# A change to a kernel

A Trainium2 kernel in raw Bass. Each change is traced through the code before it is run; then its result is given, and at the end why.

## The kernel

This version passes the check below. Parts that the changes do not touch are left out, as marked.

~~~python
from contextlib import ExitStack
import concourse.bass as bass
from concourse import mybir
F32 = mybir.dt.float32
BF16 = mybir.dt.bfloat16
F16 = mybir.dt.float16
U32 = mybir.dt.uint32
I32 = mybir.dt.int32
ALU = mybir.AluOpType
ACT = mybir.ActivationFunctionType
AX_X = mybir.AxisListType.X
P = 128
EPS = 1e-5
LOG_TINY = -87.33654
BIG = 4096.0
def xattn_moe_kernel(nc, x, ctx_in, Wq, bq, Wk, bk, Wv, bv, gate_w, gate_b, w1, b1, w2, b2, out):
    B, SQ, D = x.shape
    SKV = ctx_in.shape[1]
    E, _, H = w1.shape
    N = B * SQ
    I = SQ // P
    T = B * I
    S = E - 1
    J = S + T
    C = H // P
    SCALE = 1.0 / float(D) ** 0.5
    EXT = D + E
    ROW = EXT + 2
    FAR = 2048
    LOG_I, LOG_T, LOG_SQ = (n.bit_length() - 1 for n in (I, T, SQ))
# ... lines 31 to 33 left out
    rows_dram = nc.dram_tensor("token_rows", [N, ROW], F32).ap()
    with ExitStack() as ctx:
        def sb(name, shape, dt=F32):
            return ctx.enter_context(nc.sbuf_tensor(name, shape, dt))
        def sem(name):
            return ctx.enter_context(nc.semaphore(name))
        bank = [ctx.enter_context(nc.psum_tensor(f"bank{i}", [P, 512], F32)) for i in range(8)]
        x_sb, xg = sb("x_sb", [P, B, I, D]), sb("xg", [P, B, I, E])
        ctx_sb = sb("ctx_sb", [SKV, B, D])
        wq_sb, wk_sb, wv_sb = sb("wq_sb", [P, D]), sb("wk_sb", [P, D]), sb("wv_sb", [P, D])
        bq_sb, bk_sb, bv_col = sb("bq_sb", [P, 1]), sb("bk_sb", [P, 1]), sb("bv_col", [P, 1])
        bq_wide = sb("bq_wide", [P, P])
        bv_wide = sb("bv_wide", [SKV, EXT])
        gw_sb, gb_sb = sb("gw_sb", [P, E]), sb("gb_sb", [P, E])
        w1_sb = sb("w1_sb", [P, E, H])
# ... lines 49 to 51 left out
        b1_more, b2_more = sb("b1_more", [P, T, C]), sb("b2_more", [P, T, D])
        ident = sb("ident", [P, P])
        centre = sb("centre", [P, P])
        before = sb("before", [P, P], BF16)
# ... lines 56 to 64 left out
        minus_e = sb("minus_e", [P, E + 1])
        warm = sb("warm", [1, 1])
        ctxT, wqT = sb("ctxT", [P, B, SKV]), sb("wqT", [P, P])
        kT = sb("kT", [P, B, SKV])
        score_w = sb("score_w", [P, B, SKV + E])
        bqk = sb("bqk", [P, B, SKV + E])
        vT, v_sb = sb("vT", [P, B, SKV]), sb("v_sb", [SKV, B, EXT])
        stats, mv, varp, rstd = sb("stats", [P, T, 6]), sb("mv", [P, T, 2]), sb("varp", [P, T]), sb("rstd", [P, T])
        std = sb("std", [P, T])
        xT, s_sb = sb("xT", [P, B, I, P]), sb("s_sb", [P, B, I, SKV + E])
        p_sb, pn_sb = sb("p_sb", [P, B, I, SKV]), sb("pn_sb", [P, B, I, SKV])
        nsmax, ssum, sinv = (sb(n, [P, B, I]) for n in ("nsmax", "ssum", "sinv"))
        pT = sb("pT", [SKV, B, I, P])
        rows = sb("rows", [P, B, I, ROW])
        stats2, varp2, rstd2 = sb("stats2", [P, T, 6]), sb("varp2", [P, T]), sb("rstd2", [P, T])
        zr = sb("zr", [P, T, E])
        z, zd, ez = sb("z", [P, T, E]), sb("zd", [P, T, E]), sb("ez", [P, T, E])
        top, top_at = sb("top", [P, T, 8]), sb("top_at", [P, T, 8], U32)
        second, pick = sb("second", [P, T]), sb("pick", [P, T])
# ... lines 84 to 115 left out
        y_sb = sb("y_sb", [P, J, D])
        x_loaded = [sem(f"x_loaded{b}") for b in range(B)]
        ctx_loaded, wq_loaded, wk_loaded, wv_loaded = (sem(n) for n in (
            "ctx_loaded", "wq_loaded", "wk_loaded", "wv_loaded"))
        bk_loaded, gate_loaded, experts_loaded, b1_loaded = (sem(n) for n in (
            "bk_loaded", "gate_loaded", "experts_loaded", "b1_loaded"))
        bq_wide_ready, bqk_ps = sem("bq_wide_ready"), sem("bqk_ps")
        bq_loaded, gw_loaded, bv_col_loaded = sem("bq_loaded"), sem("gw_loaded"), sem("bv_col_loaded")
        b2_loaded = sem("b2_loaded")
        expert0_loaded = sem("expert0_loaded")
        pool_chain, dve_chain = sem("pool_chain"), sem("dve_chain")
        ident_ready, consts_ready, centre_ready, ones_bf_ready, bv_pad_ready, warm_ready = (sem(n) for n in (
            "ident_ready", "consts_ready", "centre_ready", "ones_bf_ready", "bv_pad_ready", "warm_ready"))
# ... lines 129 to 133 left out
        xT_ps, xT_ready = sem("xT_ps"), sem("xT_ready")
        b1T_ps, b1T_ready = sem("b1T_ps"), sem("b1T_ready")
        s_ps, max_ready, p_ready, pT_ps, pT_ready = (sem(n) for n in (
            "s_ps", "max_ready", "p_ready", "pT_ps", "pT_ready"))
        pn_ready, x1_ps, stats_ready = sem("pn_ready"), sem("x1_ps"), sem("stats_ready")
        xg_ready, x1_ready, zd_ready, ez_ready = (sem(n) for n in ("xg_ready", "x1_ready", "zd_ready", "ez_ready"))
        pick_ready, weight_ready, esum_ready = sem("pick_ready"), sem("weight_ready"), sem("esum_ready")
# ... lines 141 to 166 left out
        pT_bank, xT_bank = s_bank, [[bank[6], bank[7]], [bank[4], bank[5]]]
        def s_tile(b, i):
            return s_bank[b][i // 2][:, i % 2 * (SKV + E):(i % 2 + 1) * (SKV + E)]
        def x1_tile(b, i):
            return bank[4 + 2 * b + i // 2][:, (i % 2) * EXT:(i % 2 + 1) * EXT]
        def w1_of(j, c):
            return (w1_sb[:, j + 1] if j < S else w1_more[:, j - S])[:, c * P:(c + 1) * P]
        def w2_of(j, c):
            return w2_sb[:, j + 1, c, :] if j < S else w2_more[:, j - S, c, :]
        def b1_of(j, c):
            return b1T[:, j + 1, c:c + 1] if j < S else b1_more[:, j - S, c:c + 1]
        def b2_of(j):
            return b2_wide[:, j + 1, :] if j < S else b2_more[:, j - S, :]
        xsT_bank = [bank[6], bank[0]]
        act_h_bank, dve_h_bank = [bank[4], bank[2]], [bank[5], bank[3]]
        y_bank = [bank[7], bank[1]]
        HALF = C // 2
        home_bank = bank[1][:, 0:D + 1]
        own_slot, own_slot_scale = bank[3][:, 0:S], bank[6][:, 0:3 * S].rearrange("p (k j) -> p k j", k=3)
        late_slot = bank[3][:, P:P + 5 * T].rearrange("p (k j) -> p k j", k=5)
        WARM_START, WARM_CTX, WARM_ROUTER, WARM_PART, WARM_RANK, WARM_HOME, WARM_TURN = 23, 3, 40, 3, 17, 8, 5
        block = ctx.enter_context(nc.Block())
        @block.sync
        def _(sp):
            sp.dma_start(x_sb[:, 0], x_dram[0]).then_inc(x_loaded[0], 16)
            sp.dma_start(x_sb[:, 1], x_dram[1]).then_inc(x_loaded[1], 16)
            sp.dma_start(bk_sb[:, :], bk.rearrange("(d a) -> d a", a=1)).then_inc(bk_loaded, 16)
            sp.dma_start(bq_sb[:, :], bq.rearrange("(d a) -> d a", a=1)).then_inc(bq_loaded, 16)
            sp.dma_start(gw_sb[:, :], gate_w).then_inc(gw_loaded, 16)
            sp.dma_start(bv_col[:, :], bv.rearrange("(d a) -> d a", a=1)).then_inc(bv_col_loaded, 16)
            sp.dma_start(bv_wide[:, 0:D], bv.rearrange("(a d) -> a d", a=1).to_broadcast([SKV, D])).then_inc(bv_wide_loaded, 16)
            sp.dma_start(gb_sb[:, :], gate_b.rearrange("(a e) -> a e", a=1).to_broadcast([P, E])).then_inc(gate_loaded, 16)
            sp.dma_start(b1_sb[:, :], b1.rearrange("e (c q) -> (e c) q", q=P)).then_inc(b1_loaded, 16)
            for lo_e, hi_e in ((1, E // 2), (E // 2, E)):
                sp.dma_start(w1_sb[:, lo_e:hi_e], w1[lo_e:hi_e].rearrange("e d h -> d e h")).then_inc(experts_loaded, 16)
                for e in range(lo_e, hi_e):
                    sp.dma_start(w2_sb[:, e], w2[e].rearrange("(c p) d -> p c d", p=P)).then_inc(experts_loaded, 16)
            sp.dma_start(b2_wide[:, :, :], b2.rearrange("e d -> (e d)").rearrange("(a f) -> a f", a=1)
                         .to_broadcast([P, E * D])).then_inc(b2_loaded, 16)
            sp.wait_ge(rows_stored, 16 * B)
            sp.dma_start(w1_sb[:, 0], w1[0]).then_inc(expert0_loaded, 16)
            sp.dma_start(w2_sb[:, 0], w2[0].rearrange("(c p) d -> p c d", p=P)).then_inc(expert0_loaded, 16)
            sp.wait_ge(table_ready, 1)
            tiles = sp.value_load(table[0:1, T:T + 1], min_val=T, max_val=J)
            def copy_expert(k):
                e = sp.value_load(table[0:1, k:k + 1], min_val=0, max_val=E - 1)
                sp.dma_start(w1_more[:, k, :], w1_sb[:, bass.ds(e, 1), :].rearrange("p a h -> p (a h)")).then_inc(
                    w1_copied[k], 16)
                sp.dma_start(b1_more[:, k, :], b1T[:, bass.ds(e, 1), :].rearrange("p a c -> p (a c)")).then_inc(b_copied[k], 16)
                sp.dma_start(b2_more[:, k, :], b2_wide[:, bass.ds(e, 1), :].rearrange("p a d -> p (a d)")).then_inc(b_copied[k], 16)
                sp.dma_start(w2_more[:, k], w2_sb[:, bass.ds(e, 1)].rearrange("p a c d -> p (a c) d")).then_inc(w2_copied[k], 16)
            sp.wait_ge(experts_loaded, 16 * (2 + S))
            sp.wait_ge(expert0_loaded, 32)
            sp.wait_ge(b2_loaded, 16)
            sp.wait_ge(b1T_ready, 1)
            sp.wait_ge(gathered[1], 16)
            copy_expert(0)
            with ExitStack() as more:
                for j in range(T, J):
                    more.enter_context(sp.If(tiles > j))
                    copy_expert(j - S)
            sp.wait_ge(gathered[T], 16)
            sp.wait_ge(trial_done, 16)
            sp.wait_ge(y_stored, 16 * T)
            with ExitStack() as more:
                for j in range(T, J):
                    more.enter_context(sp.If(tiles > j))
                    sp.wait_ge(late_stored[j - T], 16)
        @block.gpsimd
        def _(pool):
            made = [0]
            def step(ins):
                made[0] += 1
                ins.then_inc(pool_chain, 1)
            step(pool.memset(ident[:, :], 0.0))
            pool.memset(ones_bf[:, :], 1.0).then_inc(ones_bf_ready, 1)
            pool.wait_ge(pool_chain, 1)
            pool.affine_select(out=ident[:, :], in_=ident[:, :], compare_op=ALU.not_equal, fill=1.0, base=0,
                               pattern=[[-1, P]], channel_multiplier=1).then_inc(ident_ready, 1)
            step(pool.memset(centre[:, :], -1.0 / D))
            pool.wait_ge(pool_chain, made[0])
            pool.affine_select(out=centre[:, :], in_=centre[:, :], compare_op=ALU.not_equal, fill=1.0 - 1.0 / D, base=0,
                               pattern=[[-1, P]], channel_multiplier=1).then_inc(centre_ready, 1)
            pool.memset(neg_ident[:, :], 0.0).then_inc(neg_ident_ready, 1)
            pool.wait_ge(neg_ident_ready, 1)
            pool.affine_select(out=neg_ident[:, :], in_=neg_ident[:, :], compare_op=ALU.not_equal, fill=-1.0, base=0,
                               pattern=[[-1, P]], channel_multiplier=1).then_inc(neg_ident_ready, 1)
            pool.memset(bv_wide[:, D:], 0.0).then_inc(bv_pad_ready, 1)
            step(pool.memset(before[:, :], 1.0))
            step(pool.memset(half[:, :], -0.5))
            step(pool.memset(skip0[:, :, 1:], 0.0))
            step(pool.memset(skip0[:, :, 0:1], float(P)))
            pool.wait_ge(pool_chain, made[0])
            def inverse_root(src, dst, b, at):
                pool.wait_ge(var_ready, at)
                t = slice(b * I, (b + 1) * I)
                pool.tensor_tensor(dst[:, t], src[:, t], half[:, :], ALU.pow).then_inc(rstd_ready, 1)
            inverse_root(varp, rstd, 0, 1)
            pool.wait_ge(bq_loaded, 16)
            pool.tensor_copy(bq_wide[:, :], bq_sb[:, 0:1].to_broadcast([P, P])).then_inc(bq_wide_ready, 1)
            inverse_root(varp, rstd, 1, 2)
            pool.iota(lo_iota[:, :], pattern=[[1, P]], base=-FAR, channel_multiplier=0,
                      allow_small_or_imprecise_dtypes=True).then_inc(lo_iota_ready, 1)
            step(pool.affine_select(out=before[:, :], in_=before[:, :], compare_op=ALU.is_gt, fill=0.0, base=0,
                                    pattern=[[1, P]], channel_multiplier=-1))
            pool.wait_ge(pool_chain, made[0])
            pool.affine_select(out=before[:, :], in_=before[:, :], compare_op=ALU.not_equal, fill=-float(FAR), base=0,
                               pattern=[[1, P]], channel_multiplier=-1)
# ... lines 275 to 277 left out
            for at, pattern, base, step_p in (
                    (e_iota[:, :], [[1, E]], 0, 0),
                    (j_iota[:, :], [[1, T]], S, 0), (j_less_e[:, :, :], [[1, T], [-1, E]], S - 1, 0), (thr[:, :], [[P, T]], P, 0)):
                pool.iota(at, pattern=pattern, base=base, channel_multiplier=step_p, allow_small_or_imprecise_dtypes=True)
            for b in range(B):
                ts = slice(b * I, (b + 1) * I)
                for at, step_i, base, step_p in ((token[:, ts], 1, b * SQ + 1, I), (token_part[:, ts, 0], 0, b * SQ, I),
                                                 (token_part[:, ts, 1], 1, 1, 0)):
                    last = pool.iota(at, pattern=[[step_i, I]], base=base, channel_multiplier=step_p,
                                     allow_small_or_imprecise_dtypes=True)
            last.then_inc(consts_ready, 1)
            pool.wait_ge(rstd_ready, B)
            step(pool.tensor_tensor(std[:, :], varp[:, :], rstd[:, :], ALU.mult))
            pool.wait_ge(pool_chain, made[0])
            for b in range(B):
                pool.wait_ge(max_ready, 2 * (b + 1))
                pool.tensor_tensor(xg[:, b], s_sb[:, b, :, SKV:], std[:, b * I:(b + 1) * I].unsqueeze(2).to_broadcast([P, I, E]),
                                   ALU.mult).then_inc(xg_ready, 1)
            step(pool.iota(trial_row[:, :], pattern=[[1, 1]], base=0, channel_multiplier=1))
            pool.wait_ge(pool_chain, made[0])
            pool.indirect_dma_start(trial[:, :], None, x.rearrange("b s d -> (b s) d"),
                                    bass.IndirectOffsetOnAxis(trial_row[:, 0:1], 0)).then_inc(trial_done, 16)
            for b in range(B):
                inverse_root(varp2, rstd2, b, B + b + 1)
            def split(value, parts, spare):
                step(pool.tensor_copy(parts[:, :, 0], value))
                pool.wait_ge(pool_chain, made[0])
                step(pool.tensor_tensor(parts[:, :, 1], value, parts[:, :, 0], ALU.subtract))
                step(pool.tensor_tensor(spare[:, :], value, parts[:, :, 0], ALU.subtract))
                pool.wait_ge(pool_chain, made[0])
                return pool.tensor_tensor(parts[:, :, 2], spare[:, :], parts[:, :, 1], ALU.subtract)
            split(rows[:, :, :, EXT].rearrange("p b i -> p (b i)"), x_part[:, :, :, D], mean_rest).then_inc(mean_parts_ready, 1)
            for b in range(B):
                ts = slice(b * I, (b + 1) * I)
# ... lines 312 to 315 left out
            for b in range(B):
                ts = slice(b * I, (b + 1) * I)
                pool.tensor_tensor(chosen_token[:, ts, :], chosen[:, ts, 1:], token[:, ts].unsqueeze(2).to_broadcast([P, I, S]),
                                   ALU.mult).then_inc(chosen_token_ready, 1)
            pool.wait_ge(weight_ready, 1)
            step(pool.tensor_tensor(weighted[:, :], weight[:, :], rstd2[:, :], ALU.mult))
            pool.wait_ge(pool_chain, made[0])
            pool.wait_ge(esum_ready, 1)
            pool.tensor_tensor(scale[:, :], weighted[:, :], inv_esum[:, :], ALU.mult).then_inc(scale_ready, 1)
            pool.wait_ge(scale_ready, 1)
            split(scale[:, :], scale_part, rest).then_inc(parts_ready, 1)
            def gather(j):
                pool.indirect_dma_start(gat[:, j, :], None, rows_dram,
                                        bass.IndirectOffsetOnAxis(src_row[:, j:j + 1], 0)).then_inc(gathered[j], 16)
            def scatter(j):
                pool.wait_ge(y_ready, j + 1)
                pool.indirect_dma_start(out_dram, bass.IndirectOffsetOnAxis(dst_row[:, j:j + 1], 0), y_sb[:, j, :], None,
                                        bounds_check=N - 1, oob_is_err=False).then_inc(
                                            y_stored if j < T else late_stored[j - T], 16)
            pool.wait_ge(rows_stored, 16 * B)
# ... lines 336 to 355 left out
        def _(act):
# ... lines 357 to 361 left out
            act.activation(warm[:, :], warm[:, :], ACT.Exp)
            def evict_pairs(b, h, to, banks, rows_n, done, ready):
                act.wait_ge(done, 2 * b + h + 1)
                act.copy(to[:, b, 2 * h:2 * h + 2], banks[b][h][0:rows_n, 0:2 * P]
                         .rearrange("p (i q) -> p i q", i=2)).then_inc(ready, 1)
            def evict_xT(b, h):
                evict_pairs(b, h, xT, xT_bank, P, xT_ps, xT_ready)
            evict_xT(0, 0)
            act.wait_ge(ctxT_ps, 1)
            act.copy(ctxT[:, :, :], bank[0][:, 0:B * SKV].rearrange("p (b s) -> p b s", b=B)).then_inc(ctxT_ready, 1)
            evict_xT(0, 1)
            act.wait_ge(kT_ps, 1)
            act.wait_ge(bk_loaded, 16)
            act.activation(kT[:, :, :], bank[2][:, 0:B * SKV].rearrange("p (b s) -> p b s", b=B), ACT.Identity,
                           bias=bk_sb[:, 0:1]).then_inc(kT_ready, 1)
            act.wait_ge(wqT_ps, 1)
            act.copy(wqT[:, :], bank[1][:, 0:P]).then_inc(wqT_ready, 1)
            evict_xT(1, 0)
            act.wait_ge(sw_ps, 1)
            act.mul(score_w[:, :, 0:SKV], bank[3][:, 0:B * SKV].rearrange("p (b s) -> p b s", b=B), SCALE).then_inc(
                score_w_ready, 1)
            evict_xT(1, 1)
            act.wait_ge(vT_ps, 1)
            act.wait_ge(bv_col_loaded, 16)
            act.activation(vT[:, :, :], bank[7][:, 0:B * SKV].rearrange("p (b s) -> p b s", b=B), ACT.Identity,
                           bias=bv_col[:, 0:1]).then_inc(vT_ready, 1)
            def spread_slots(h):
                act.wait_ge(lo_iota_ready, 1)
                act.copy(slot_iota[:, h:h + 1, :, :], lo_iota[:, :].unsqueeze(1).unsqueeze(3).to_broadcast([P, 1, P, 2])).then_inc(
                    slot_iota_ready, 1)
            def exp_scores(b, h):
                act.wait_ge(max_ready, 2 * b + h + 1)
                for i in (2 * h, 2 * h + 1):
                    act.activation(p_sb[:, b, i], s_sb[:, b, i, 0:SKV], ACT.Exp, bias=nsmax[:, b, i:i + 1],
                                   accum_out=ssum[:, b, i:i + 1]).then_inc(p_ready, 1)
            for b in range(B):
                for h in range(I // 2):
                    exp_scores(b, h)
            for h in range(I // 2):
                evict_pairs(0, h, pT, pT_bank, SKV, pT_ps, pT_ready)
            spread_slots(0)
            for h in range(I // 2):
                evict_pairs(1, h, pT, pT_bank, SKV, pT_ps, pT_ready)
            for k in range(2 * B):
                act.wait_ge(stats_ready, k + 1)
                act.copy(rows[:, k // 2, k % 2 * 2:k % 2 * 2 + 2, 0:EXT],
                         bank[4 + k][:, 0:2 * EXT].rearrange("p (i d) -> p i d", i=2)).then_inc(x1_ready, 1)
                if k < 2:
                    spread_slots(k + 1)
# ... lines 411 to 418 left out
            def keep_part(k, part):
                return act.copy(x_part[:, 2 * k:2 * k + 2, part, 0:D],
                                bank[4 + k][:, 0:2 * EXT].rearrange("p (i d) -> p i d", i=2)[:, :, 0:D])
# ... lines 422 to 431 left out
            def copy_xsT(j):
                act.wait_ge(xsT_ps, j + 1)
                act.copy(xsT[:, j % 2], xsT_bank[j % 2][:, 0:P]).then_inc(xsT_ready, 1)
            def relu_half(j):
                if j >= S:
                    act.wait_ge(b_copied[j - S], 32)
                act.wait_ge(act_h_ps, j + 1)
                for c in range(HALF):
                    act.activation(hT[:, j % 2, c], act_h_bank[j % 2][:, c * P:(c + 1) * P], ACT.Relu,
                                   bias=b1_of(j, c)).then_inc(act_h_ready, 1)
# ... lines 442 to 464 left out
        def _(dve):
            made = [0]
            def step(ins):
                made[0] += 1
                ins.then_inc(dve_chain, 1)
                return made[0]
            def settled(at=None):
                dve.wait_ge(dve_chain, made[0] if at is None else at)
            def over_e(a, n=E):
                return a.unsqueeze(2).to_broadcast([a.shape[0], a.shape[1], n])
            def over_t(a, n=T):
                return a.unsqueeze(1).to_broadcast([a.shape[0], n, a.shape[1]])
            def over_slots(a):
                return a[:, :].rearrange("p (h u) -> p h u", u=2).unsqueeze(2).to_broadcast([P, T // 2, P, 2])
            dve.memset(warm[:, :], 0.0).then_inc(warm_ready, 1)
            step(dve.memset(bqk[:, :, SKV:], 0.0))
            def x_stats(b):
                dve.wait_ge(x_loaded[b], 16)
                for i in range(I):
                    last = step(dve.bn_stats(stats[:, b * I + i, :], x_sb[:, b, i]))
                return last
            def x_variance(b, last):
                for i in range(I):
                    settled(last - I + 1 + i)
                    at = step(dve.bn_aggr(mv[:, b * I + i, :], stats[:, b * I + i, :]))
                settled(at)
                t = slice(b * I, (b + 1) * I)
                dve.tensor_scalar(varp[:, t], mv[:, t, 1], EPS, None, ALU.add).then_inc(var_ready, 1)
            x_variance(0, x_stats(0))
            x_variance(1, x_stats(1))
            dve.wait_ge(gwc_ps, 1)
            dve.tensor_copy(score_w[:, :, SKV:], over_t(bank[0][:, 0:E], B)).then_inc(gwc_ready, 1)
            dve.wait_ge(bqk_ps, 1)
            bqk_at = step(dve.tensor_scalar(bqk[:, :, 0:SKV], bank[6][:, 0:B * SKV].rearrange("p (b s) -> p b s", b=B), SCALE, None,
                                            ALU.mult))
            settled(bqk_at)
            def final_scores(b, i):
                dve.wait_ge(s_ps, 2 * b + i // 2 + 1)
                dve.wait_ge(rstd_ready, b + 1)
                t = b * I + i
                return step(dve.scalar_tensor_tensor(out=s_sb[:, b, i], in0=s_tile(b, i), scalar=rstd[:, t:t + 1],
                                                     in1=bqk[:, b], op0=ALU.mult, op1=ALU.add))
            def maxima(b, h, at):
                settled(at)
                dve.tensor_reduce(nsmax[:, b, 2 * h:2 * h + 2], s_sb[:, b, 2 * h:2 * h + 2, 0:SKV], AX_X, ALU.max,
                                  negate=True).then_inc(max_ready, 1)
            def softmax(b):
                dve.wait_ge(p_ready, I * (b + 1))
                step(dve.reciprocal(sinv[:, b], ssum[:, b]))
                settled()
                dve.tensor_tensor(pn_sb[:, b], p_sb[:, b], over_e(sinv[:, b], SKV), ALU.mult).then_inc(pn_ready, 1)
            final_scores(0, 0)
            maxima(0, 0, final_scores(0, 1))
            final_scores(0, 2)
            at = final_scores(0, 3)
            final_scores(1, 0)
            maxima(0, 1, at)
            at = final_scores(1, 1)
            final_scores(1, 2)
            maxima(1, 0, at)
            maxima(1, 1, final_scores(1, 3))
            softmax(0)
            dve.wait_ge(v_ps, 1)
            dve.wait_ge(bv_wide_loaded, 16)
            dve.wait_ge(bv_pad_ready, 1)
            dve.tensor_tensor(v_sb[:, :, :], bank[2][0:SKV, 0:B * EXT].rearrange("p (b d) -> p b d", b=B),
                              over_t(bv_wide[:, :], B), ALU.add).then_inc(v_ready, 1)
            softmax(1)
            def first_stats(k):
                t = 2 * k
                dve.wait_ge(x1_ps, k + 1)
                dve.bn_stats(stats2[:, t, :], x1_tile(t // I, t % I)[:, 0:D])
            def second_stats(k):
                t = 2 * k + 1
                dve.bn_stats(stats2[:, t, :], x1_tile(t // I, t % I)[:, 0:D]).then_inc(stats_ready, 1)
            def pair_mean(k):
                dve.wait_ge(stats_ready, k + 1)
                for t in (2 * k, 2 * k + 1):
                    at = step(dve.bn_aggr(rows[:, t // I, t % I, EXT:], stats2[:, t, :]))
                return at
            def batch_variance(b, means_at):
                settled(means_at)
                ts = slice(b * I, (b + 1) * I)
                dve.tensor_scalar(varp2[:, ts], rows[:, b, :, EXT + 1], EPS, None, ALU.add).then_inc(var_ready, 1)
            for k in range(2):
                first_stats(k)
# ... lines 551 to 561 left out
            def normalized_logits(b):
                dve.wait_ge(x1_ready, 2 * (b + 1))
                dve.wait_ge(rstd_ready, B + b + 1)
                ts = slice(b * I, (b + 1) * I)
                return step(dve.tensor_tensor(zr[:, ts, :], rows[:, b, :, D:EXT], over_e(rstd2[:, ts], E), ALU.mult))
            def logits(b, zr_at):
                ts = slice(b * I, (b + 1) * I)
                settled(zr_at)
                return step(dve.tensor_tensor(z[:, ts, :], zr[:, ts, :], over_t(gb_sb[:, :], I), ALU.add))
            def best_of(b, z_at):
                settled(z_at)
                for t in range(b * I, (b + 1) * I):
                    dve.max(top[:, t, :], z[:, t, :]).then_inc(top_ready, 1)
            def indices(t):
                dve.wait_ge(top_ready, t + 1)
                return step(dve.max_index(top_at[:, t, :], top[:, t, :], z[:, t, :]))
# ... lines 578 to 596 left out
            dve.tensor_tensor(chosen[:, 0:T, :], over_t(e_iota[:, :]), over_e(pick[:, :]),
                              ALU.is_equal).then_inc(chosen_ready, 1)
            dve.tensor_scalar(chosen_first[:, :], pick[:, :], 1.0, None, ALU.is_equal).then_inc(chosen_first_ready, 1)
            first_at = step(dve.tensor_tensor(first_best[:, :], second[:, :], top_at[:, :, 0], ALU.is_le))
            dve.wait_ge(ez_ready, 1)
# ... lines 602 to 615 left out
            def home_hots(half):
                at = slice(half * T // 4, (half + 1) * T // 4)
                dve.tensor_tensor(home_hot[:, at], own_hot[:, at], chosen_first[:, half * T // 2:(half + 1) * T // 2].rearrange(
                    "p (h u) -> p h u", u=2).unsqueeze(2).to_broadcast([P, T // 4, P, 2]), ALU.mult).then_inc(home_hot_ready, 1)
            home_hots(0)
            dve.wait_ge(own_ps, 1)
# ... lines 622 to 624 left out
            dve.tensor_tensor(own_scale[:, :, :, :], chosen[:, 0:T, 1:].unsqueeze(2).to_broadcast([P, T, 3, S]),
                              scale_part[:, :, :].unsqueeze(3).to_broadcast([P, T, 3, S]), ALU.mult).then_inc(own_scale_ready, 1)
            rtok_at = step(dve.tensor_scalar(rtok[:, :], rank16[:, :], float(FAR), None, ALU.add))
            dve.tensor_scalar(own_tile[:, :], pick[:, :], -1.0, None, ALU.add).then_inc(own_tile_ready, 1)
            settled(rtok_at)
            hi_at = step(dve.tensor_single_scalar(hi[:, :], rtok[:, :], P.bit_length() - 1, ALU.arith_shift_right))
# ... lines 631 to 646 left out
            def home_rows():
                dve.wait_ge(home_ps, 1)
                settled(own_sum_at)
                dve.tensor_scalar(xs[:, 0], home_bank[:, 0:D], home_bank[:, D:D + 1], slot_scale[:, 0:1], ALU.subtract,
                                  ALU.mult).then_inc(xs_ready, 1)
            def late_hot_rows(moved_at):
                settled(moved_at)
                tile_at = step(dve.tensor_tensor(tile_of[:, :], from_own[:, :], moved[:, :], ALU.add))
                dve.tensor_tensor(late_hot[:, :, :, :], slot_iota[:, :, :, :], over_slots(lo16), ALU.is_equal)
                settled(tile_at)
                return step(dve.tensor_tensor(hit[:, :, :], over_e(tile_of[:, :], T), over_t(j_iota[:, :]), ALU.is_equal))
            def late_hits(hit_at):
                settled(hit_at)
                dve.tensor_tensor(hit_part[:, :, :, :], hit[:, :, :].unsqueeze(2).to_broadcast([P, T, 5, T]),
                                  token_part[:, :, :].unsqueeze(3).to_broadcast([P, T, 5, T]), ALU.mult).then_inc(hit_ready, 1)
            def late_rows():
                dve.wait_ge(late_ps, 1)
                row_at = step(dve.tensor_reduce(late_row[:, :], late_slot[:, 0:2].rearrange("p k j -> p j k"), AX_X, ALU.add))
                step(dve.tensor_reduce(slot_scale[:, S:], late_slot[:, 2:].rearrange("p k j -> p j k"), AX_X,
                                       ALU.add))
                settled(row_at)
                dve.tensor_scalar(src_row[:, S:], late_row[:, :], -1.0, 0.0, ALU.add, ALU.max).then_inc(late_src_ready, 1)
            def late_goals():
                empty_at = step(dve.tensor_scalar(empty[:, S:], late_row[:, :], 0.0, BIG, ALU.is_equal, ALU.mult))
                settled(empty_at)
                dve.scalar_tensor_tensor(out=dst_row[:, S:], in0=late_row[:, :], scalar=-1.0, in1=empty[:, S:],
                                         op0=ALU.add, op1=ALU.add).then_inc(dst_ready, 1)
            def late_table():
                step(dve.tensor_tensor(cmpj[:, :, :], over_t(first[0:1, 1:]), j_less_e[:, :, :], ALU.is_le))
                tiles_at = step(dve.tensor_scalar(table[:, T:T + 1], first[0:1, E:E + 1], float(E), None, ALU.add))
                settled(tiles_at - 1)
                expert_at = step(dve.tensor_reduce(expert_f[:, :], cmpj[:, :, :], AX_X, ALU.add))
                settled(expert_at)
                dve.tensor_scalar(table[:, 0:T], expert_f[:, :], float(E - 1), None, ALU.min).then_inc(table_ready, 1)
            def scale_rows(j):
                dve.wait_ge(gathered[j], 16)
                dve.tensor_scalar(xs[:, j % 2], gat[:, j, 0:D], gat[:, j, EXT:EXT + 1], slot_scale[:, j:j + 1], ALU.subtract,
                                  ALU.mult).then_inc(xs_ready, 1)
            def relu_half(j):
                if j >= S:
                    dve.wait_ge(b_copied[j - S], 32)
                if j == 0:
                    dve.wait_ge(b1T_ready, 1)
                dve.wait_ge(dve_h_ps, j + 1)
                for c in range(HALF, C):
                    dve.tensor_scalar(hT[:, j % 2, c], dve_h_bank[j % 2][:, (c - HALF) * P:(c - HALF + 1) * P],
                                      b1_of(j, c), 0.0, ALU.add, ALU.max).then_inc(dve_h_ready, 1)
            def add_b2(j):
                if j >= S:
                    dve.wait_ge(b_copied[j - S], 32)
                if j >= 2:
                    dve.wait_ge(y_ready, j - 1)
                dve.tensor_tensor(xb2[:, j % 2], home_bank[:, 0:D] if j == 0 else gat[:, j, 0:D], b2_of(j), ALU.add).then_inc(xb2_ready, 1)
            def add_residual(j):
                dve.wait_ge(xb2_ready, j + 1)
                dve.wait_ge(y_ps, j + 1)
                dve.tensor_tensor(y_sb[:, j, :], y_bank[j % 2][:, 0:D], xb2[:, j % 2], ALU.add).then_inc(y_ready, 1)
            tiles = None
            def read_tiles():
                nonlocal tiles
                dve.wait_ge(table_ready, 1)
                tiles = dve.value_load(table[0:1, T:T + 1], min_val=T, max_val=J)
# ... lines 709 to 744 left out
            def finish(j):
                add_b2(j - 1)
                add_residual(j - 2)
                add_b2(j)
                add_residual(j - 1)
                relu_half(j)
                add_residual(j)
# ... lines 752 to 763 left out
        def _(pe):
            def keep_warm(n, to):
                for _ in range(n):
                    pe.matmul(to[:, 0:P], ones_bf[:, :], ones_bf[:, :], start=True, stop=True)
            pe.wait_ge(ones_bf_ready, 1)
            keep_warm(WARM_START, bank[5])
            pe.wait_ge(ident_ready, 1)
            def transpose_x(b, h):
                pe.wait_ge(x_loaded[b], 16)
                for i in (2 * h, 2 * h + 1):
                    ins = pe.transpose(xT_bank[b][h][:, i % 2 * P:(i % 2 + 1) * P], x_sb[:, b, i], ident[:, :])
                ins.then_inc(xT_ps, 1)
            transpose_x(0, 0)
            pe.wait_ge(ctx_loaded, 16)
            for b in range(B):
                ins = pe.transpose(bank[0][:, b * SKV:(b + 1) * SKV], ctx_sb[:, b, :], ident[0:SKV, 0:SKV])
            ins.then_inc(ctxT_ps, 1)
            transpose_x(0, 1)
            keep_warm(WARM_CTX, bank[5])
            pe.wait_ge(wk_loaded, 16)
            pe.wait_ge(ctxT_ready, 1)
            ctxT_all = ctxT[:, :, :].rearrange("p b s -> p (b s)")
            kT_all = kT[:, :, :].rearrange("p b s -> p (b s)")
            pe.matmul(bank[2][:, 0:B * SKV], wk_sb[:, :], ctxT_all, start=True, stop=True).then_inc(kT_ps, 1)
            pe.wait_ge(centre_ready, 1)
            pe.wait_ge(wq_loaded, 16)
            pe.matmul(bank[1][:, 0:P], wq_sb[:, :], centre[:, :], start=True, stop=True).then_inc(wqT_ps, 1)
            transpose_x(1, 0)
            transpose_x(1, 1)
            pe.wait_ge(kT_ready, 1)
            pe.wait_ge(wqT_ready, 1)
            pe.matmul(bank[3][:, 0:B * SKV], wqT[:, :], kT_all, start=True, stop=True).then_inc(sw_ps, 1)
            pe.wait_ge(gw_loaded, 16)
            pe.matmul(bank[0][:, 0:E], centre[:, :], gw_sb[:, :], start=True, stop=True).then_inc(gwc_ps, 1)
            pe.wait_ge(bq_wide_ready, 1)
            pe.matmul(bank[6][:, 0:B * SKV], bq_wide[:, :], kT_all, start=True, stop=True).then_inc(bqk_ps, 1)
            def score_pair(b, h):
                pe.wait_ge(xT_ready, 2 * b + h + 1)
                for i in (2 * h, 2 * h + 1):
                    ins = pe.matmul(s_tile(b, i), xT[:, b, i], score_w[:, b], start=True, stop=True)
                ins.then_inc(s_ps, 1)
            v_bank = bank[2]
            def values(b):
                pe.matmul(v_bank[0:SKV, b * EXT:b * EXT + D], ctxT[:, b, :], wv_sb[:, :], start=True, stop=True)
            pe.wait_ge(score_w_ready, 1)
            pe.wait_ge(gwc_ready, 1)
            score_pair(0, 0)
            pe.wait_ge(wv_loaded, 16)
            pe.matmul(bank[7][:, 0:B * SKV], wv_sb[:, :], ctxT_all, start=True, stop=True).then_inc(vT_ps, 1)
            score_pair(0, 1)
            score_pair(1, 0)
            score_pair(1, 1)
            def add_x(b):
                for i in range(I):
                    pe.matmul(x1_tile(b, i)[:, 0:D], xT[:, b, i], ident[:, :], is_transpose=True, start=i % 2 == 0,
                              stop=False, skip_group_check=True)
            def add_gates(b):
                pe.wait_ge(xg_ready, b + 1)
                for h in range(I // 2):
                    pe.matmul(bank[4 + 2 * b + h][:, 0:2 * EXT].rearrange("p (i d) -> p i d", i=2)[:, :, D:], ident[:, :],
                              xg[:, b, 2 * h:2 * h + 2, :], start=False, stop=False, skip_group_check=True)
            add_x(0)
            pe.wait_ge(max_ready, 1)
            pe.wait_ge(vT_ready, 1)
            add_x(1)
            add_gates(0)
            pe.wait_ge(max_ready, 3)
            for b in range(B):
                values(b)
            pe.wait_ge(vT_ready, 1)
            for b in range(B):
                ins = pe.matmul(v_bank[0:SKV, b * EXT + D:(b + 1) * EXT], vT[:, b, :], score_w[:, b, SKV:],
                                start=True, stop=True)
            ins.then_inc(v_ps, 1)
            def transpose_p(b):
                pe.wait_ge(pn_ready, b + 1)
                for i in range(I):
                    ins = pe.transpose(pT_bank[b][i // 2][0:SKV, i % 2 * P:(i % 2 + 1) * P], pn_sb[:, b, i], ident[:, :])
                    if i % 2 == 1:
                        ins.then_inc(pT_ps, 1)
            def attend_pair(b, h):
                pe.wait_ge(pT_ready, 2 * b + h + 1)
                for i in (2 * h, 2 * h + 1):
                    ins = pe.matmul(x1_tile(b, i), pT[:, b, i], v_sb[:, b], start=False, stop=True, skip_group_check=True)
                ins.then_inc(x1_ps, 1)
            transpose_p(0)
            add_gates(1)
            pe.wait_ge(v_ready, 1)
            attend_pair(0, 0)
            transpose_p(1)
            attend_pair(0, 1)
            attend_pair(1, 0)
            attend_pair(1, 1)
            pe.wait_ge(b1_loaded, 16)
            pe.transpose(bank[1][:, 0:E * C], b1_sb[:, :], ident[0:E * C, 0:E * C]).then_inc(b1T_ps, 1)
            keep_warm(WARM_ROUTER, bank[2])
            def take_off(k, part):
                pe.matmul(bank[4 + k][:, 0:2 * EXT].rearrange("p (i d) -> p i d", i=2)[:, :, 0:D], neg_ident[:, :],
                          x_part[:, 2 * k:2 * k + 2, part, 0:D], start=False, stop=True, skip_group_check=True).then_inc(
                              high_gone if part == 0 else mid_gone, 1)
            pe.wait_ge(neg_ident_ready, 2)
# ... lines 865 to 881 left out
            pe.matmul(rank, before[:, :], chosen[:, :, :].rearrange("p t e -> p (t e)"), start=False, stop=True,
                      skip_group_check=True).then_inc(rank_ps, 1)
            keep_warm(WARM_RANK, bank[0])
            pe.wait_ge(own_hot_ready, 1)
            pe.wait_ge(chosen_token_ready, B)
            for t in range(T):
                ins = pe.matmul(own_slot, own_hot[:, t // 2, :, t % 2], chosen_token[:, t], start=t == 0, stop=t == T - 1)
            ins.then_inc(own_ps, 1)
            pe.wait_ge(mean_parts_ready, 1)
            def bring_home(half):
                pe.wait_ge(home_hot_ready, half + 1)
                pe.wait_ge(low_ready, 2 * B)
                for t in range(half * T // 2, (half + 1) * T // 2):
                    for k in range(3):
                        ins = pe.matmul(home_bank, home_hot[:, t // 2, :, t % 2], x_part[:, t, k, :],
                                        start=t == 0 and k == 0, stop=t == T - 1 and k == 2)
                return ins
            bring_home(0)
            pe.wait_ge(own_scale_ready, 1)
            for t in range(T):
                ins = pe.matmul(own_slot_scale.rearrange("p k j -> p (k j)"), own_hot[:, t // 2, :, t % 2],
                                own_scale[:, t].rearrange("p k j -> p (k j)"), start=t == 0, stop=t == T - 1)
            ins.then_inc(own_scale_ps, 1)
            bring_home(1).then_inc(home_ps, 1)
            keep_warm(WARM_HOME, bank[0])
            def turn_x(j):
                pe.wait_ge(xs_ready, j + 1)
                pe.transpose(xsT_bank[j % 2][:, 0:P], xs[:, j % 2], ident[:, :]).then_inc(xsT_ps, 1)
            def layer1(j, part=range(C)):
                if j >= S:
                    pe.wait_ge(w1_copied[j - S], 16)
                pe.wait_ge(xsT_ready, j + 1)
                for c in part:
# ... lines 915 to 918 left out
                    if c in (HALF - 1, C - 1):
                        ins.then_inc(done, 1)
                    if j == 1 and c == 0:
                        turn_x(2)
            def late_slots():
                pe.wait_ge(hit_ready, 1)
                for t in range(T):
                    ins = pe.matmul(late_slot.rearrange("p k j -> p (k j)"), late_hot[:, t // 2, :, t % 2],
                                    hit_part[:, t].rearrange("p k j -> p (k j)"), start=t == 0, stop=t == T - 1)
                ins.then_inc(late_ps, 1)
            def layer2(j):
                if j >= S:
# ... lines 931 to 935 left out
                for c in range(C):
# ... lines 937 to 941 left out
                    if j == 0 and c == HALF - 1:
                        turn_x(1)
                ins.then_inc(y_ps, 1)
            def step_and_next(j):
                if j == 0:
# ... lines 947 to 969 left out
            def finish(j):
                layer2(j - 1)
                layer1(j, range(HALF, C))
                layer2(j)
# ... lines 974 to 979 left out
_INS = ['x', 'ctx_1024', 'L0_xattn_Wq', 'L0_xattn_bq', 'L0_xattn_Wk', 'L0_xattn_bk', 'L0_xattn_Wv', 'L0_xattn_bv',
        'L0_ffn_gate_w', 'L0_ffn_gate_b', 'L0_ffn_w1', 'L0_ffn_b1', 'L0_ffn_w2', 'L0_ffn_b2']
def kernel(**inputs):
# ... lines 983 to 988 left out
    for name in _INS:
        a = _np.ascontiguousarray(inputs[name])
        arrays[f"in_{name}"] = a
        args.append(nc.dram_tensor(f"in_{name}", a.shape, _mybir.dt.from_np(a.dtype), kind="ExternalInput").ap())
    shape = inputs['x'].shape
    args.append(nc.dram_tensor("out_0", shape, _mybir.dt.float32, kind="ExternalOutput").ap())
# ... lines 995 to 998 left out
~~~

## The check

Each version is built for the chip and then run in the instruction-level simulator with its race detector on. The run must end, and the outputs must be finite and agree with the reference within bounds. A version can fail by a data race, a semaphore race, a deadlock, NaN or inf, wrong values, a read of memory that it has not written, or a refusal by the build. The simulator fills memory that was never written with NaN and refuses most reads of bytes that still belong to an earlier tile. The race detector takes semaphore waits and drains, with what follows from them, as order. Queue order serves between TensorE's matmuls and transposes, except in the row-tile case below; on another engine it does not order a compute instruction's write after an earlier compute instruction's read, whatever the distance. It also counts as data races, when nothing orders them, two engines on one PSUM bank and 32-partition quadrant, reads included; two matmuls from different row tiles of one tiling mode into one bank and quadrant; and two Pool instructions in which different Q7 cores both read or both write the same 16 partitions, the cores being counted from each operand's start partition. A wait on an engine's compute instruction covers its earlier compute instructions. Most reads of SBUF or PSUM bytes last written under another tensor's name are refused, padding included.

## Change 1, to the kernel above

~~~diff
--- before.py
+++ after.py
@@ -38,7 +38,7 @@
         def sem(name):
             return ctx.enter_context(nc.semaphore(name))
         bank = [ctx.enter_context(nc.psum_tensor(f"bank{i}", [P, 512], F32)) for i in range(8)]
-        x_sb, xg = sb("x_sb", [P, B, I, D]), sb("xg", [P, B, I, E])
+        x_sb = sb("x_sb", [P, B, I, D])
         ctx_sb = sb("ctx_sb", [SKV, B, D])
         wq_sb, wk_sb, wv_sb = sb("wq_sb", [P, D]), sb("wk_sb", [P, D]), sb("wv_sb", [P, D])
         bq_sb, bk_sb, bv_col = sb("bq_sb", [P, 1]), sb("bk_sb", [P, 1]), sb("bv_col", [P, 1])
@@ -68,13 +68,13 @@
         kT = sb("kT", [P, B, SKV])
         score_w = sb("score_w", [P, B, SKV + E])
         bqk = sb("bqk", [P, B, SKV + E])
-        vT, v_sb = sb("vT", [P, B, SKV]), sb("v_sb", [SKV, B, EXT])
+        vT, v_sb = sb("vT", [P, B, SKV]), sb("v_sb", [SKV + E, B, EXT])
         stats, mv, varp, rstd = sb("stats", [P, T, 6]), sb("mv", [P, T, 2]), sb("varp", [P, T]), sb("rstd", [P, T])
         std = sb("std", [P, T])
         xT, s_sb = sb("xT", [P, B, I, P]), sb("s_sb", [P, B, I, SKV + E])
-        p_sb, pn_sb = sb("p_sb", [P, B, I, SKV]), sb("pn_sb", [P, B, I, SKV])
+        p_sb, pn_sb = sb("p_sb", [P, B, I, SKV]), sb("pn_sb", [P, B, I, SKV + E])
         nsmax, ssum, sinv = (sb(n, [P, B, I]) for n in ("nsmax", "ssum", "sinv"))
-        pT = sb("pT", [SKV, B, I, P])
+        pT = sb("pT", [SKV + E, B, I, P])
         rows = sb("rows", [P, B, I, ROW])
         stats2, varp2, rstd2 = sb("stats2", [P, T, 6]), sb("varp2", [P, T]), sb("rstd2", [P, T])
         zr = sb("zr", [P, T, E])
@@ -119,7 +119,7 @@
             "ctx_loaded", "wq_loaded", "wk_loaded", "wv_loaded"))
         bk_loaded, gate_loaded, experts_loaded, b1_loaded = (sem(n) for n in (
             "bk_loaded", "gate_loaded", "experts_loaded", "b1_loaded"))
-        bq_wide_ready, bqk_ps = sem("bq_wide_ready"), sem("bqk_ps")
+        bq_wide_ready, bqk_ps, bqk_ready = sem("bq_wide_ready"), sem("bqk_ps"), sem("bqk_ready")
         bq_loaded, gw_loaded, bv_col_loaded = sem("bq_loaded"), sem("gw_loaded"), sem("bv_col_loaded")
         b2_loaded = sem("b2_loaded")
         expert0_loaded = sem("expert0_loaded")
@@ -184,7 +184,7 @@
         home_bank = bank[1][:, 0:D + 1]
         own_slot, own_slot_scale = bank[3][:, 0:S], bank[6][:, 0:3 * S].rearrange("p (k j) -> p k j", k=3)
         late_slot = bank[3][:, P:P + 5 * T].rearrange("p (k j) -> p k j", k=5)
-        WARM_START, WARM_CTX, WARM_ROUTER, WARM_PART, WARM_RANK, WARM_HOME, WARM_TURN = 23, 3, 40, 3, 17, 8, 5
+        WARM_START, WARM_CTX, WARM_ROUTER, WARM_PART, WARM_RANK, WARM_HOME, WARM_TURN = 28, 8, 40, 3, 17, 8, 5
         block = ctx.enter_context(nc.Block())
         @block.sync
         def _(sp):
@@ -252,6 +252,12 @@
             pool.affine_select(out=neg_ident[:, :], in_=neg_ident[:, :], compare_op=ALU.not_equal, fill=-1.0, base=0,
                                pattern=[[-1, P]], channel_multiplier=1).then_inc(neg_ident_ready, 1)
             pool.memset(bv_wide[:, D:], 0.0).then_inc(bv_pad_ready, 1)
+            v_at = pool.memset(v_sb[:, :, :], 0.0)
+            step(v_at)
+            pool.wait_ge(pool_chain, made[0])
+            step(pool.affine_select(out=v_sb[:, :, :], in_=v_sb[:, :, :], compare_op=ALU.not_equal, fill=1.0, base=D - SKV,
+                                    pattern=[[0, B], [-1, EXT]], channel_multiplier=1))
+            pool.wait_ge(pool_chain, made[0])
             step(pool.memset(before[:, :], 1.0))
             step(pool.memset(half[:, :], -0.5))
             step(pool.memset(skip0[:, :, 1:], 0.0))
@@ -291,7 +297,7 @@
             pool.wait_ge(pool_chain, made[0])
             for b in range(B):
                 pool.wait_ge(max_ready, 2 * (b + 1))
-                pool.tensor_tensor(xg[:, b], s_sb[:, b, :, SKV:], std[:, b * I:(b + 1) * I].unsqueeze(2).to_broadcast([P, I, E]),
+                pool.tensor_tensor(pn_sb[:, b, :, SKV:], s_sb[:, b, :, SKV:], std[:, b * I:(b + 1) * I].unsqueeze(2).to_broadcast([P, I, E]),
                                    ALU.mult).then_inc(xg_ready, 1)
             step(pool.iota(trial_row[:, :], pattern=[[1, 1]], base=0, channel_multiplier=1))
             pool.wait_ge(pool_chain, made[0])
@@ -366,20 +372,20 @@
                          .rearrange("p (i q) -> p i q", i=2)).then_inc(ready, 1)
             def evict_xT(b, h):
                 evict_pairs(b, h, xT, xT_bank, P, xT_ps, xT_ready)
-            evict_xT(0, 0)
             act.wait_ge(ctxT_ps, 1)
             act.copy(ctxT[:, :, :], bank[0][:, 0:B * SKV].rearrange("p (b s) -> p b s", b=B)).then_inc(ctxT_ready, 1)
-            evict_xT(0, 1)
             act.wait_ge(kT_ps, 1)
             act.wait_ge(bk_loaded, 16)
             act.activation(kT[:, :, :], bank[2][:, 0:B * SKV].rearrange("p (b s) -> p b s", b=B), ACT.Identity,
                            bias=bk_sb[:, 0:1]).then_inc(kT_ready, 1)
             act.wait_ge(wqT_ps, 1)
             act.copy(wqT[:, :], bank[1][:, 0:P]).then_inc(wqT_ready, 1)
-            evict_xT(1, 0)
+            evict_xT(0, 0)
             act.wait_ge(sw_ps, 1)
             act.mul(score_w[:, :, 0:SKV], bank[3][:, 0:B * SKV].rearrange("p (b s) -> p b s", b=B), SCALE).then_inc(
                 score_w_ready, 1)
+            evict_xT(0, 1)
+            evict_xT(1, 0)
             evict_xT(1, 1)
             act.wait_ge(vT_ps, 1)
             act.wait_ge(bv_col_loaded, 16)
@@ -398,10 +404,10 @@
                 for h in range(I // 2):
                     exp_scores(b, h)
             for h in range(I // 2):
-                evict_pairs(0, h, pT, pT_bank, SKV, pT_ps, pT_ready)
+                evict_pairs(0, h, pT, pT_bank, SKV + E, pT_ps, pT_ready)
             spread_slots(0)
             for h in range(I // 2):
-                evict_pairs(1, h, pT, pT_bank, SKV, pT_ps, pT_ready)
+                evict_pairs(1, h, pT, pT_bank, SKV + E, pT_ps, pT_ready)
             for k in range(2 * B):
                 act.wait_ge(stats_ready, k + 1)
                 act.copy(rows[:, k // 2, k % 2 * 2:k % 2 * 2 + 2, 0:EXT],
@@ -495,9 +501,9 @@
             dve.wait_ge(gwc_ps, 1)
             dve.tensor_copy(score_w[:, :, SKV:], over_t(bank[0][:, 0:E], B)).then_inc(gwc_ready, 1)
             dve.wait_ge(bqk_ps, 1)
-            bqk_at = step(dve.tensor_scalar(bqk[:, :, 0:SKV], bank[6][:, 0:B * SKV].rearrange("p (b s) -> p b s", b=B), SCALE, None,
-                                            ALU.mult))
-            settled(bqk_at)
+            dve.tensor_scalar(bqk[:, :, 0:SKV], bank[2][:, 0:B * SKV].rearrange("p (b s) -> p b s", b=B), SCALE, None,
+                              ALU.mult).then_inc(bqk_ready, 1)
+            dve.wait_ge(bqk_ready, 1)
             def final_scores(b, i):
                 dve.wait_ge(s_ps, 2 * b + i // 2 + 1)
                 dve.wait_ge(rstd_ready, b + 1)
@@ -512,7 +518,7 @@
                 dve.wait_ge(p_ready, I * (b + 1))
                 step(dve.reciprocal(sinv[:, b], ssum[:, b]))
                 settled()
-                dve.tensor_tensor(pn_sb[:, b], p_sb[:, b], over_e(sinv[:, b], SKV), ALU.mult).then_inc(pn_ready, 1)
+                dve.tensor_tensor(pn_sb[:, b, :, 0:SKV], p_sb[:, b], over_e(sinv[:, b], SKV), ALU.mult).then_inc(pn_ready, 1)
             final_scores(0, 0)
             maxima(0, 0, final_scores(0, 1))
             final_scores(0, 2)
@@ -527,7 +533,7 @@
             dve.wait_ge(v_ps, 1)
             dve.wait_ge(bv_wide_loaded, 16)
             dve.wait_ge(bv_pad_ready, 1)
-            dve.tensor_tensor(v_sb[:, :, :], bank[2][0:SKV, 0:B * EXT].rearrange("p (b d) -> p b d", b=B),
+            dve.tensor_tensor(v_sb[0:SKV, :, :], bank[2][0:SKV, 0:B * EXT].rearrange("p (b d) -> p b d", b=B),
                               over_t(bv_wide[:, :], B), ALU.add).then_inc(v_ready, 1)
             softmax(1)
             def first_stats(k):
@@ -773,12 +779,10 @@
                 for i in (2 * h, 2 * h + 1):
                     ins = pe.transpose(xT_bank[b][h][:, i % 2 * P:(i % 2 + 1) * P], x_sb[:, b, i], ident[:, :])
                 ins.then_inc(xT_ps, 1)
-            transpose_x(0, 0)
             pe.wait_ge(ctx_loaded, 16)
             for b in range(B):
                 ins = pe.transpose(bank[0][:, b * SKV:(b + 1) * SKV], ctx_sb[:, b, :], ident[0:SKV, 0:SKV])
             ins.then_inc(ctxT_ps, 1)
-            transpose_x(0, 1)
             keep_warm(WARM_CTX, bank[5])
             pe.wait_ge(wk_loaded, 16)
             pe.wait_ge(ctxT_ready, 1)
@@ -788,15 +792,15 @@
             pe.wait_ge(centre_ready, 1)
             pe.wait_ge(wq_loaded, 16)
             pe.matmul(bank[1][:, 0:P], wq_sb[:, :], centre[:, :], start=True, stop=True).then_inc(wqT_ps, 1)
-            transpose_x(1, 0)
-            transpose_x(1, 1)
+            transpose_x(0, 0)
+            transpose_x(0, 1)
             pe.wait_ge(kT_ready, 1)
             pe.wait_ge(wqT_ready, 1)
             pe.matmul(bank[3][:, 0:B * SKV], wqT[:, :], kT_all, start=True, stop=True).then_inc(sw_ps, 1)
             pe.wait_ge(gw_loaded, 16)
             pe.matmul(bank[0][:, 0:E], centre[:, :], gw_sb[:, :], start=True, stop=True).then_inc(gwc_ps, 1)
             pe.wait_ge(bq_wide_ready, 1)
-            pe.matmul(bank[6][:, 0:B * SKV], bq_wide[:, :], kT_all, start=True, stop=True).then_inc(bqk_ps, 1)
+            pe.matmul(bank[2][:, 0:B * SKV], bq_wide[:, :], kT_all, start=True, stop=True).then_inc(bqk_ps, 1)
             def score_pair(b, h):
                 pe.wait_ge(xT_ready, 2 * b + h + 1)
                 for i in (2 * h, 2 * h + 1):
@@ -805,28 +809,24 @@
             v_bank = bank[2]
             def values(b):
                 pe.matmul(v_bank[0:SKV, b * EXT:b * EXT + D], ctxT[:, b, :], wv_sb[:, :], start=True, stop=True)
+            transpose_x(1, 0)
             pe.wait_ge(score_w_ready, 1)
             pe.wait_ge(gwc_ready, 1)
             score_pair(0, 0)
+            transpose_x(1, 1)
+            score_pair(0, 1)
             pe.wait_ge(wv_loaded, 16)
             pe.matmul(bank[7][:, 0:B * SKV], wv_sb[:, :], ctxT_all, start=True, stop=True).then_inc(vT_ps, 1)
-            score_pair(0, 1)
+            pe.wait_ge(bqk_ready, 1)
             score_pair(1, 0)
             score_pair(1, 1)
             def add_x(b):
                 for i in range(I):
                     pe.matmul(x1_tile(b, i)[:, 0:D], xT[:, b, i], ident[:, :], is_transpose=True, start=i % 2 == 0,
                               stop=False, skip_group_check=True)
-            def add_gates(b):
-                pe.wait_ge(xg_ready, b + 1)
-                for h in range(I // 2):
-                    pe.matmul(bank[4 + 2 * b + h][:, 0:2 * EXT].rearrange("p (i d) -> p i d", i=2)[:, :, D:], ident[:, :],
-                              xg[:, b, 2 * h:2 * h + 2, :], start=False, stop=False, skip_group_check=True)
             add_x(0)
-            pe.wait_ge(max_ready, 1)
             pe.wait_ge(vT_ready, 1)
             add_x(1)
-            add_gates(0)
             pe.wait_ge(max_ready, 3)
             for b in range(B):
                 values(b)
@@ -836,9 +836,10 @@
                                 start=True, stop=True)
             ins.then_inc(v_ps, 1)
             def transpose_p(b):
+                pe.wait_ge(xg_ready, b + 1)
                 pe.wait_ge(pn_ready, b + 1)
                 for i in range(I):
-                    ins = pe.transpose(pT_bank[b][i // 2][0:SKV, i % 2 * P:(i % 2 + 1) * P], pn_sb[:, b, i], ident[:, :])
+                    ins = pe.transpose(pT_bank[b][i // 2][0:SKV + E, i % 2 * P:(i % 2 + 1) * P], pn_sb[:, b, i], ident[:, :])
                     if i % 2 == 1:
                         ins.then_inc(pT_ps, 1)
             def attend_pair(b, h):
@@ -847,7 +848,6 @@
                     ins = pe.matmul(x1_tile(b, i), pT[:, b, i], v_sb[:, b], start=False, stop=True, skip_group_check=True)
                 ins.then_inc(x1_ps, 1)
             transpose_p(0)
-            add_gates(1)
             pe.wait_ge(v_ready, 1)
             attend_pair(0, 0)
             transpose_p(1)
~~~

### Trace

1. Hunks, in order:
   - `xg` is dropped.
   - `v_sb` and `pT` grow to SKV+E partitions. `pn_sb` rows grow to SKV+E.
   - `bqk_ready` is new.
   - WARM_START goes to 28 and WARM_CTX to 8.
   - Pool adds a memset and an affine_select of `v_sb`, both on `pool_chain`.
   - Pool's gate product goes to `pn_sb[:, b, :, SKV:]`.
   - ACT evicts xT in new places, and pT with SKV+E rows.
   - DVE reads bqk from bank 2 and signals `bqk_ready`. It writes `pn_sb[..., 0:SKV]` and `v_sb[0:SKV]`.
   - PE moves `transpose_x` and the vT matmul, and the bqk matmul goes to bank 2.
   - PE drops `add_gates` and one `max_ready` wait, waits `xg_ready` in `transpose_p`, and transposes SKV+E columns.

2. Shapes. `gates` slices and `for h in range(I // 2)` with `xT_bank` as 2x2 give B=2, I=4, T=8. D=128 from `ident` and the xT tiles. SKV and E come from unprinted inputs. The new partition size needs SKV+E <= 128. No printed line fixes SKV. With SKV=64 and E=8, used as an illustration, the size is 72. In space, `xg` gives up B*I*E*4 = 256 bytes and `pn_sb` takes 256, while `v_sb` and `pT` keep their bytes per partition.

3. What does `v_sb` hold? The select's value is D-SKV+p-col, and fill 1.0 lands where it is zero. For p=SKV that is col 128, for p=SKV+7 col 135, so an identity in gate columns. For p=0 it is col 64, a stray 1 in rows below SKV. DVE writes all EXT columns of `v_sb[0:SKV]`, so the stray ones vanish if that write comes later. The memset is stepped and waited before the in-place select, and both start at partition 0.

4. Is DVE's `v_sb` write ordered after Pool's select? `bv_pad_ready` is incremented before the memset, so that wait proves nothing. However, Pool waits `pool_chain` at the select's count before going on to `inverse_root(varp, rstd, 0, 1)`, whose completion increments `rstd_ready`. DVE's `final_scores` waits `rstd_ready` at 1 and 2 before reaching the v addition. The select is therefore complete. PE reads rows SKV and above after `v_ready`, which inherits this order.

5. `pool_chain` counts: ident 1, centre 2, then v memset 3, wait 3, select 4, wait 4. Later waits use `made[0]`, so they shift with it. All increments come from Pool; none can be substituted.

6. `pn_sb` has two writers on disjoint columns: DVE 0:64, Pool 64:72. `transpose_p(b)` waits `xg_ready` b+1 and `pn_ready` b+1. Both halves are therefore written before PE reads all 72 columns. Pool's product waits `max_ready` 2 and 4, which cover the gate columns of `s_sb`, written by the same `final_scores`. `nsmax` and exp still use 0:SKV only.

7. Arithmetic in banks 4 to 7. `add_x` has start=True for even i, which clears bits over the whole bank; odd i uses start=False. Gate columns 128:136 and 264:272 therefore have clear bits when `attend_pair` arrives with start=False. The Trainium skill's PSUM page says a matmul without the first flag overwrites where the bit is clear. Columns 0:128 have bits set by the fp32 transpose, so they accumulate. Attend now gives sum(p*v) plus s*std through the identity rows in gate columns, and adds finite value times 0 elsewhere. That equals the old sum of xg and attention.

8. Does removing `add_gates` lose a needed wait? It waited `xg_ready` 1 and 2; `transpose_p` now has both, before the matching attends. The dropped `max_ready` 1 stood before `add_x(1)`, which writes banks 6 and 7. Formerly DVE read bqk from bank 6. Now bank 6 carries only xT(0,0), whose eviction `score_pair(0, 0)` awaited through `xT_ready` 1. Bank 7's vT read is covered by `vT_ready`. For `add_x(0)`, banks 4 and 5 are covered by `xT_ready` 3 and 4.

9. Bank 7 earlier: the vT matmul overwrites the xT(0,1) tile. `score_w_ready` no longer implies its eviction, because ACT does `evict_xT(0, 1)` after that multiply. The matmul now follows `score_pair(0, 1)`, which waits `xT_ready` 2, the completion of exactly that copy.

10. Bank 2: kT is written, ACT reads it, and PE waits `kT_ready` before the bqk matmul. DVE reads it and increments `bqk_ready`. `s_bank` is in lines left out; can a score pair hit bank 2 before that? Existing order narrows it. `transpose_p(0)` writes `pT_bank[0]`, i.e. `s_bank[0]`, before PE waits `v_ready`, while DVE may be reading v in bank 2. A version that passes therefore cannot have bank 2 in `s_bank[0]`. Banks 4 to 7 hold live x1 tiles at the p transposes, so `s_bank` lies within banks 0 to 3. Pairs (0,0) and (0,1) thus avoid bank 2, and `bqk_ready` stands before pair (1,0). Banks 0, 1 and 3 are released by `gwc_ready`, `wqT_ready` and `score_w_ready`, all awaited before pair (0,0).

11. Values then write bank 2 after `max_ready` 3, as before. That signal follows `final_scores(1, 0)`, `(1, 1)` and `(1, 2)` on DVE. Nothing changed in these reads.

12. DVE bqk: the memset of columns SKV onward was formerly covered by `settled(bqk_at)`. Waiting `bqk_ready` on a later DVE instruction covers the earlier memset too. `made` drops by one and later numbers are computed from it, so no literal count is stale.

13. Deadlock search.
    - ACT order: ctxT, kT, wqT, evict 00, score_w, evict 01, 10, 11, vT.
    - PE order: ctxT, kT, wqT, x00, x01, sw, gwc, bqk, x10, then wait `score_w_ready`, pair 00, x11, pair 01, vT, `bqk_ready`, pairs 10 and 11.
    - At `score_w_ready` ACT needs `xT_ps` 1 and `sw_ps`, both issued. Pair 01 needs `xT_ready` 2, whose `xT_ps` 2 is done. ACT's counts 1 to 4 match PE's transpose order.
    - DVE needs `gwc_ps` and `bqk_ps`, both ahead of PE's wait.
    - `xg_ready` 1 needs `max_ready` 2, which follows `final_scores(1, 0)` and so pair 10, long issued. `xg_ready` 2 needs `max_ready` 4, from pair 11.
    - No cycle.

14. Operands: `transpose_p` output is [72, 128] at partition 0 in PSUM, input [128, 72]. `evict_pairs` reads 72 rows into `pT`, all written by the transposes. Attend contracts over 72 on both sides. The extra `keep_warm` matmuls write bank 5 before `transpose_x(1, 1)`, on the same engine. Removed `xg` has no remaining printed use.

15. Weighing. No printed line leaves a fault. The riskiest new access is DVE's overwrite of `v_sb[0:SKV]` after Pool's fill, closed by `dve.wait_ge(rstd_ready, b + 1)` behind Pool's chain wait; next is bank 2, closed by `pe.wait_ge(bqk_ready, 1)`. Residual doubt is SKV+E against 128 and the unseen `s_bank` line. The forecast is a pass.

Verdict before the run: it passes the check (chance of passing: 88 in 100).

### Result

The version passed the check.

## Why change 1 passed

A near version failed with a data race:

~~~text
PsumBankConflict: PSUM bank conflict (core 0): Activation READ(bank6) and the earlier PE WRITE(bank6) both use PSUM bank 6, partitions 0-31, and nothing orders them: the earlier instruction is PE instruction #47 and engine Activation is only synchronized with PE instructions through #42.
Prior Instruction I-1545 :  PE Matmult wait:S[bq_wide_ready]>=1 out=[dt.float32@bank6_set:[[512, 128], [1, 154]]] in=[dt.float32@kT_set:[[154, 128], [1, 154]], dt.float32@bq_wide_set:[[128, 128], [1, 128]]] start_tensor_calc=True stop_tensor_calc=True tile_size=(128, 128) tile_position=(0, 0)  update:S[bqk_ps]++1
[cut]
~~~

From that version to this one:

~~~diff
--- before.py
+++ after.py
@@ -120,5 +120,5 @@
         bk_loaded, gate_loaded, experts_loaded, b1_loaded = (sem(n) for n in (
             "bk_loaded", "gate_loaded", "experts_loaded", "b1_loaded"))
-        bq_wide_ready, bqk_ps = sem("bq_wide_ready"), sem("bqk_ps")
+        bq_wide_ready, bqk_ps, bqk_ready = sem("bq_wide_ready"), sem("bqk_ps"), sem("bqk_ready")
         bq_loaded, gw_loaded, bv_col_loaded = sem("bq_loaded"), sem("gw_loaded"), sem("bv_col_loaded")
         b2_loaded = sem("b2_loaded")
@@ -502,7 +502,7 @@
             dve.tensor_copy(score_w[:, :, SKV:], over_t(bank[0][:, 0:E], B)).then_inc(gwc_ready, 1)
             dve.wait_ge(bqk_ps, 1)
-            bqk_at = step(dve.tensor_scalar(bqk[:, :, 0:SKV], bank[6][:, 0:B * SKV].rearrange("p (b s) -> p b s", b=B), SCALE, None,
-                                            ALU.mult))
-            settled(bqk_at)
+            dve.tensor_scalar(bqk[:, :, 0:SKV], bank[2][:, 0:B * SKV].rearrange("p (b s) -> p b s", b=B), SCALE, None,
+                              ALU.mult).then_inc(bqk_ready, 1)
+            dve.wait_ge(bqk_ready, 1)
             def final_scores(b, i):
                 dve.wait_ge(s_ps, 2 * b + i // 2 + 1)
@@ -801,5 +801,5 @@
             pe.matmul(bank[0][:, 0:E], centre[:, :], gw_sb[:, :], start=True, stop=True).then_inc(gwc_ps, 1)
             pe.wait_ge(bq_wide_ready, 1)
-            pe.matmul(bank[6][:, 0:B * SKV], bq_wide[:, :], kT_all, start=True, stop=True).then_inc(bqk_ps, 1)
+            pe.matmul(bank[2][:, 0:B * SKV], bq_wide[:, :], kT_all, start=True, stop=True).then_inc(bqk_ps, 1)
             def score_pair(b, h):
                 pe.wait_ge(xT_ready, 2 * b + h + 1)
@@ -818,4 +818,5 @@
             pe.wait_ge(wv_loaded, 16)
             pe.matmul(bank[7][:, 0:B * SKV], wv_sb[:, :], ctxT_all, start=True, stop=True).then_inc(vT_ps, 1)
+            pe.wait_ge(bqk_ready, 1)
             score_pair(1, 0)
             score_pair(1, 1)
@@ -825,5 +826,4 @@
                               stop=False, skip_group_check=True)
             add_x(0)
-            pe.wait_ge(max_ready, 1)
             pe.wait_ge(vT_ready, 1)
             add_x(1)
~~~

The weak place is the life of bank 6. `xT_bank[0][0]` is `bank[6]`, and change 1 moves `evict_xT(0, 0)` on ACT to after the `wqT` copy. In the old kernel that eviction was ACT's first copy, so PE's `pe.wait_ge(kT_ready, 1)` also covered it before the bqk matmul wrote bank 6. After the move, `kT_ready` and `wqT_ready` both fire before the eviction and do not cover it.

The near version kept `pe.matmul(bank[6][:, 0:B * SKV], bq_wide...)`. Its message names that PE write and an ACT read of bank 6; the read is `evict_xT(0, 0)`: counted from the printed PE code, instruction #42 is the last transpose of `transpose_x(0, 0)`, for which that eviction waits, and #47 is the bqk matmul. The rule, from the check's text, the message and the skill's PSUM page, is that two engines on one bank and quadrant need an order.

This version writes `bank[2][:, 0:B * SKV]` instead. The earlier user of bank 2 there is the kT result, which ACT has read before `kT_ready`, and PE waits on that first. DVE then reads bank 2 and increments `bqk_ready`, which PE awaits before `score_pair(1, 0)`. The line of `s_bank` is left out, so its use of bank 2 is likely, not shown. `values(b)` comes later still, behind `max_ready` 3.

On a chip. No chip run of this version is shown, and a pass in the simulator leaves that open.

The trace in hindsight. The forecast was right. Step 10 decided it, with step 8 on bank 6, though neither says that the moved eviction is what made bank 6 unusable for bqk.

False:
- Step 6, "DVE 0:64, Pool 64:72": the message's 154 columns give SKV = 77, so DVE writes 0:77 and Pool starts at 77.
- Step 14, "output is [72, 128]": it is 77 + E rows.
- Step 3, "For p=0 it is col 64": it is col 51.

Step 2 had marked SKV=64 as an illustration; these steps dropped that mark. E is not printed, so 136 and 264:272 are illustrations too. Step 10 inferred `s_bank`, whose line is left out, from the printed order. The pass settles the doubt on SKV+E against 128 and on `s_bank`, within the simulator.

To carry over. When a PSUM eviction is moved later on its engine, list every later write to that bank and check that the semaphore each writer waits on still fires after the eviction. If the write is moved to another bank, check that bank's last reader and next writer as well.
